# Re-slotting of the attention step: late probability transposes, the query-mask pieces on the vector engine, and the record handed to the expert phase

A Trainium2 kernel in raw Bass, reviewed for correctness before it was run.

## The reference

~~~python
import numpy as np
import jax
import jax.numpy as jnp
def _softmax(x, axis=-1):
    return jax.nn.softmax(x, axis=axis)
def _gelu(x):
    return jax.nn.gelu(x, approximate=True)
def _silu(x):
    return jax.nn.silu(x)
def _sigmoid(x):
    return jax.nn.sigmoid(x)
def _layernorm(x, axis=-1, eps=1e-05):
    m = jnp.mean(x, axis=axis, keepdims=True)
    v = jnp.var(x, axis=axis, keepdims=True)
    return (x - m) / jnp.sqrt(v + eps)
def _scatter_add(tgt, idx, src, axis=0):
    return tgt.at[idx].add(src)
def _segment_sum(src, seg, n):
    return jax.ops.segment_sum(src, seg, n)
kernel_name = 'mk_seq_postln_d1_jaxref_r8_28b925'
def setup_inputs(seed: int=0):
    np.random.seed(seed)
    _w = jnp.asarray
    def _L0_attn_setup():
        import math
        import jax, jax.numpy as jnp
        import numpy as np
        B, T, C, H = (8, 128, 128, 16)
        HD = C // H
        key = jax.random.key(seed)
        ks = jax.random.split(key, 7)
        return {'x': jax.random.normal(ks[0], (B, T, C), dtype=jnp.float32), 'Wattn': jax.random.normal(ks[1], (C, 3 * C), dtype=jnp.float32) * 0.02, 'battn': jax.random.normal(ks[2], (3 * C,), dtype=jnp.float32) * 0.02, 'Wproj': jax.random.normal(ks[3], (C, C), dtype=jnp.float32) * 0.02, 'bproj': jax.random.normal(ks[4], (C,), dtype=jnp.float32) * 0.02, 'embk': jax.random.normal(ks[5], (T, HD), dtype=jnp.float32) * 0.02, 'embv': jax.random.normal(ks[6], (T, HD), dtype=jnp.float32) * 0.02}
    _L0_attn_in = _L0_attn_setup()
    def _L0_ffn_setup():
        import jax, jax.numpy as jnp
        import numpy as np
        B, S, H, I, E_ROUTED, TOP_K = (8, 256, 128, 256, 8, 2)
        def _expert(x, Wg, Wu, Wd):
            return jax.nn.silu(x @ Wg.T) * (x @ Wu.T) @ Wd.T
        key = jax.random.key(seed)
        ks = jax.random.split(key, 9)
        s = 0.02
        return {'x': jax.random.normal(ks[0], (B, S, H), dtype=jnp.float32), 'Wg_s': jax.random.normal(ks[1], (I, H), dtype=jnp.float32) * s, 'Wu_s': jax.random.normal(ks[2], (I, H), dtype=jnp.float32) * s, 'Wd_s': jax.random.normal(ks[3], (H, I), dtype=jnp.float32) * s, 'Wg': jax.random.normal(ks[4], (E_ROUTED, I, H), dtype=jnp.float32) * s, 'Wu': jax.random.normal(ks[5], (E_ROUTED, I, H), dtype=jnp.float32) * s, 'Wd': jax.random.normal(ks[6], (E_ROUTED, H, I), dtype=jnp.float32) * s, 'Wr': jax.random.normal(ks[7], (E_ROUTED, H), dtype=jnp.float32) * s, 'rb': jnp.zeros((E_ROUTED,), dtype=jnp.float32)}
    _L0_ffn_in = _L0_ffn_setup()
    _d = {'L0_attn_x': _L0_attn_in['x'], 'L0_attn_Wattn': _L0_attn_in['Wattn'], 'L0_attn_battn': _L0_attn_in['battn'], 'L0_attn_Wproj': _L0_attn_in['Wproj'], 'L0_attn_bproj': _L0_attn_in['bproj'], 'L0_attn_embk': _L0_attn_in['embk'], 'L0_attn_embv': _L0_attn_in['embv'], 'L0_ffn_Wg_s': _L0_ffn_in['Wg_s'], 'L0_ffn_Wu_s': _L0_ffn_in['Wu_s'], 'L0_ffn_Wd_s': _L0_ffn_in['Wd_s'], 'L0_ffn_Wg': _L0_ffn_in['Wg'], 'L0_ffn_Wu': _L0_ffn_in['Wu'], 'L0_ffn_Wd': _L0_ffn_in['Wd'], 'L0_ffn_Wr': _L0_ffn_in['Wr'], 'L0_ffn_rb': _L0_ffn_in['rb']}
    _x0 = _d['L0_attn_x']
    _d['L0_attn_x'] = jax.random.normal(jax.random.fold_in(jax.random.key(seed), 1), (16, 256, 128), dtype=_x0.dtype)
    del _x0
    return _d
def reference(L0_attn_x, L0_attn_Wattn, L0_attn_battn, L0_attn_Wproj, L0_attn_bproj, L0_attn_embk, L0_attn_embv, L0_ffn_Wg_s, L0_ffn_Wu_s, L0_ffn_Wd_s, L0_ffn_Wg, L0_ffn_Wu, L0_ffn_Wd, L0_ffn_Wr, L0_ffn_rb):
    def _L0_attn_ref(x, Wattn, battn, Wproj, bproj, embk, embv):
        import math
        import jax, jax.numpy as jnp
        import numpy as np
        B, T, C, H = (8, 128, 128, 16)
        HD = C // H
        b, t, c = x.shape
        qkv = x @ Wattn + battn
        q, k, v = jnp.split(qkv, 3, axis=-1)
        q = q.reshape(b, t, H, HD).transpose(0, 2, 1, 3)
        k = k.reshape(b, t, H, HD).transpose(0, 2, 1, 3)
        v = v.reshape(b, t, H, HD).transpose(0, 2, 1, 3)
        idx = jnp.arange(t)
        rel = jnp.tril(idx[:, None] - idx[None, :])
        rk = embk[rel]
        rv = embv[rel]
        scale = 1.0 / math.sqrt(HD)
        att1 = jnp.einsum('bhtd,bhsd->bhts', q, k) * scale
        att2 = jnp.einsum('bhtd,tsd->bhts', q, rk)
        att = att1 + att2
        causal = idx[None, :] <= idx[:, None]
        att = jnp.where(causal[None, None], att, -jnp.inf)
        att = jax.nn.softmax(att, axis=-1)
        y1 = jnp.einsum('bhts,bhsd->bhtd', att, v)
        y2 = jnp.einsum('bhts,tsd->bhtd', att, rv)
        y = (y1 + y2).transpose(0, 2, 1, 3).reshape(b, t, c)
        return y @ Wproj + bproj
    def _L0_ffn_ref(x, Wg_s, Wu_s, Wd_s, Wg, Wu, Wd, Wr, rb):
        import jax, jax.numpy as jnp
        import numpy as np
        B, S, H, I, E_ROUTED, TOP_K = (8, 256, 128, 256, 8, 2)
        def _expert(x, Wg, Wu, Wd):
            return jax.nn.silu(x @ Wg.T) * (x @ Wu.T) @ Wd.T
        shared = _expert(x, Wg_s, Wu_s, Wd_s)
        logits = jnp.einsum('bsh,eh->bse', x, Wr) + rb
        probs = jax.nn.sigmoid(logits)
        scores, idx = jax.lax.top_k(probs, TOP_K)
        cw = (jax.nn.one_hot(idx, E_ROUTED, dtype=x.dtype) * scores[..., None]).sum(-2)
        out = shared
        for e in range(E_ROUTED):
            out = out + cw[..., e:e + 1] * _expert(x, Wg[e], Wu[e], Wd[e])
        return out
    x = L0_attn_x
    x = _layernorm(x + _L0_attn_ref(x, L0_attn_Wattn, L0_attn_battn, L0_attn_Wproj, L0_attn_bproj, L0_attn_embk, L0_attn_embv), axis=-1)
    x = _layernorm(x + _L0_ffn_ref(x, L0_ffn_Wg_s, L0_ffn_Wu_s, L0_ffn_Wd_s, L0_ffn_Wg, L0_ffn_Wu, L0_ffn_Wd, L0_ffn_Wr, L0_ffn_rb), axis=-1)
    return x
_drawn_inputs = setup_inputs
def setup_inputs(seed=0):
    import zlib
    import numpy as np
    out = dict(_drawn_inputs(seed))
    spreads = {'L0_ffn_rb': (0.0, 0.8)}
    factors = {'L0_attn_Wattn': 7.242,
     'L0_attn_battn': 8.0,
     'L0_attn_Wproj': 6.179,
     'L0_attn_bproj': 2.747,
     'L0_attn_embk': 8.0,
     'L0_attn_embv': 8.0,
     'L0_ffn_Wg_s': 6.703,
     'L0_ffn_Wu_s': 6.509,
     'L0_ffn_Wd_s': 6.449,
     'L0_ffn_Wg': 8.0,
     'L0_ffn_Wu': 8.0,
     'L0_ffn_Wd': 8.0,
     'L0_ffn_Wr': 8.0}
    for name, (base, spread) in spreads.items():
        noise = np.random.default_rng([zlib.crc32(name.encode()), seed]).standard_normal(out[name].shape)
        drawn = base * np.exp(spread * noise) if base else spread * noise
        out[name] = jnp.asarray(drawn.astype(out[name].dtype))
    for name, factor in factors.items():
        out[name] = (out[name] * factor).astype(out[name].dtype)
    return out
~~~

## The kernel before

This version passed the check below.

Parts that the change does not touch are left out, as marked.

~~~python
from contextlib import ExitStack
from types import SimpleNamespace
import concourse.bass as bass
from concourse import mybir
ALU = mybir.AluOpType
ACT = mybir.ActivationFunctionType
AX = mybir.AxisListType
F32 = mybir.dt.float32
F16 = mybir.dt.float16
BF16 = mybir.dt.bfloat16
P = 128
EPS = 1e-5
def attention_and_experts(nc, x, xT, Wqkv, bqk, bv, Wp, bp, ekrows, evrows, Wup, Wdn, WrT, rb,
                          ident_in, m8_in, mh_in, sel8_in, causal_in, tri_in, out):
    B, T, C = x.shape
    H = 16
    D = C // H
    REL = T - P
    G = T // 8
    PAIRS = G // 2
    SCALE = 1.0 / float(D) ** 0.5
    E1 = Wup.shape[2]
    E = E1 - 1
    I = Wup.shape[3]
    TILES = B * T // P
    assert C == P and T == 2 * P and D == 8 and I == 2 * P and REL == P
    outer = ExitStack()
    with outer:
        def sem(name):
            return outer.enter_context(nc.semaphore(name))
        def keep(name, shape, dt):
            return outer.enter_context(nc.sbuf_tensor(name, shape, dt))
        R = keep("R", [P, TILES, C], F32)
# ... lines 34 to 39 left out
        rb_bc = keep("rb_bc", [P, E], F32)
        ident = keep("ident", [P, P], F32)
        tri = keep("tri", [P, E, E], F32)
        z2 = keep("z2", [P, H, 8, 16], F32)
        yT1 = keep("yT1", [P, T], F32)
        yT2 = keep("yT2", [P, T], F32)
        den = keep("den", [P, T], F32)
        ysum = keep("ysum", [P, T], F32)
        rden = keep("rden", [P, T], F32)
        yT = keep("yT", [P, T], F32)
        xpb = keep("xpb", [P, 2, C], F32)
        rt = keep("rt", [P, 2, C], F32)
        lnst = keep("lnst", [P, 2, 6], F32)
        lnmv = keep("lnmv", [P, 2, 2], F32)
        lntmp = keep("lntmp", [P, 4, 2], F32)
        wp = keep("wp", [P, C], F32)
        y1d = [nc.dram_tensor(f"y1d{i}", [H, 2 * D, T], F32, kind="Internal").ap() for i in range(2)]
        y2d = [nc.dram_tensor(f"y2d{i}", [H, D, T], F32, kind="Internal").ap() for i in range(2)]
        y_spill = sem("y_spill")
        moe_weights_in = sem("moe_weights_in")
        w_split = sem("w_split")
        const_in = sem("const_in")
        att = ExitStack()
        with att:
            def sb(name, shape, dt):
                return att.enter_context(nc.sbuf_tensor(name, shape, dt))
# ... lines 66 to 76 left out
            ESW = T + 8
# ... lines 78 to 92 left out
            WB = [P * (g // (G // 2) + 1) for g in range(G)]
            PB = [sum(WB[:g]) for g in range(G)]
# ... lines 95 to 98 left out
            S = [att.enter_context(nc.psum_tensor(f"S{i}", [P, 512], F32)) for i in range(4)]
            TB = [att.enter_context(nc.psum_tensor(f"TB{i}", [P, 512], F32)) for i in range(3)]
            XB = att.enter_context(nc.psum_tensor("XB", [P, 512], F32))
            qd = [nc.dram_tensor(f"qd{i}", [2, D, H, T], F16, kind="Internal").ap() for i in range(2)]
# ... lines 103 to 126 left out
            y_ready = sem("y_ready")
            y_out_a = sem("y_out_a")
            y_out_v = sem("y_out_v")
            y_back = sem("y_back")
            ysum_done = sem("ysum_done")
            rden_done = sem("rden_done")
            qbdl_done = sem("qbdl_done")
            st_done = sem("st_done")
            ln_chain = sem("ln_chain")
            x1_done = sem("x1_done")
            xturn_ready = sem("xturn_ready")
            xh_done = sem("xh_done")
            xl_done = sem("xl_done")
            wup_in = sem("wup_in")
            yT_done = sem("yT_done")
            xpb_done = sem("xpb_done")
            proj_ready = sem("proj_ready")
            r_done = sem("r_done")
            ORDER = [15, 14, 13, 12, 11, 10, 1, 0, 9, 8, 3, 2, 7, 6, 5, 4]
            assert sorted(ORDER) == list(range(PAIRS))
            def bank(o, par):
                return S[(o + 2 * par) % 4]
            GROUPS = [(28, 1), (28, 0), (24, 1), (24, 0), (20, 1), (20, 0), (0, 0), (16, 1), (16, 0), (4, 0), (12, 0),
                      (8, 0)]
            SLOT = [3, 4, 5, 6, 7, 8, 9, 11, 12, 13, 15, None]
            NG = len(GROUPS)
            PT1_LAST = 7
            BY_ACT = [1, 3, 5, 6, 8, 10, 11]
            BY_DVE = [k for k in range(NG) if k not in BY_ACT]
            Y_ACT = [0, 2, 4]
            Y_DVE = [1, 3, 5]
            PIECES = 4
            GP = G // PIECES
            Y_SPILLS = 4 + 16
            def count(k, ks):
                return sum(1 for j in ks if j <= k)
            def y_out_wait(eng, n, k):
                if k in Y_ACT:
                    eng.wait_ge(y_out_a, n * len(Y_ACT) + count(k, Y_ACT))
                else:
                    eng.wait_ge(y_out_v, n * len(Y_DVE) + count(k, Y_DVE))
            def group_out_wait(eng, n, k):
                if k in BY_ACT:
                    eng.wait_ge(tr_out_a, n * len(BY_ACT) + count(k, BY_ACT))
                else:
                    eng.wait_ge(tr_out_v, n * len(BY_DVE) + count(k, BY_DVE))
            block = att.enter_context(nc.Block())
            @block.sync
            def _(sp):
                def load_xT(m, par):
                    sp.dma_start(xTb[par][:, :], xT[:, bass.ds(m * T, T)]).then_inc(xT_in[par], 16)
                def load_xb(n):
                    sp.dma_start(xb[:, :, :], x[bass.ds(n, 1), :, :].rearrange(
                        "o (i p) c -> p (o i) c", p=P)).then_inc(xb_in, 16)
                def spill_q(m, par):
                    sp.wait_ge(qlo_done, m + 1)
                    for a in range(2):
                        sp.dma_start(qd[par][a].rearrange("d h t -> h d t"), qs[:, a, :]).then_inc(q_spill, 16)
                def spread_q(m, par):
                    sp.wait_ge(q_spill, m * 32 + 32)
                    if not (isinstance(m, int) and m == 0):
                        sp.wait_ge(q2_done, m)
                    for a in range(2):
# ... lines 190 to 192 left out
                def spill_y1(n, par):
                    y_out_wait(sp, n, 0)
                    y_out_wait(sp, n, 1)
                    for hq in range(4):
                        sp.dma_start(y1d[par].rearrange("(j q) r t -> q r j t", q=4)[hq],
                                     z1[32 * hq:32 * hq + 2 * D, :, :]).then_inc(y_spill, 16)
                def spill_y2(n, par, half, rs):
                    if half == 0:
                        y_out_wait(sp, n, Y_ACT[-1])
                        y_out_wait(sp, n, Y_DVE[-1])
                    for r in rs:
                        row, tt = 64 * half + D * r, 7 - r
                        at = P * half + 16 * tt
                        sp.dma_start(y2d[par].rearrange("h d t -> d h t")[:, :, at:at + 16],
                                     z2[row:row + D, :, tt, :]).then_inc(y_spill, 16)
                def back_y(n, par):
                    sp.wait_ge(y_spill, (n + 1) * (16 * Y_SPILLS))
                    sp.wait_ge(yT_done, n + 1)
                    for dst, src in ((yT1, y1d[par][:, 0:D, :]), (den, y1d[par][:, D:2 * D, :]), (yT2, y2d[par])):
                        sp.dma_start(dst[:, :], src).then_inc(y_back, 16)
                def step(n, par, first=False, last=False):
# ... lines 214 to 235 left out
                for dst, src in ((mh, mh_in), (m8, m8_in), (ek32, ekrows), (sel8, sel8_in), (causal, causal_in),
                                 (ident, ident_in)):
                    sp.dma_start(dst[:, :], src).then_inc(const_in, 16)
                spill_q(0, 0)
# ... lines 240 to 246 left out
            def _(pool):
# ... lines 248 to 250 left out
                pool.dma_start(evw[:, :, :, :, :].rearrange("p b j r d -> p (b j r d)"), evrows).then_inc(late_in, 16)
                pool.dma_start(wp[:, :], Wp).then_inc(late_in, 16)
                pool.dma_start(wup32, Wup[:, 0, :, :]).then_inc(wup_in, 16)
                pool.dma_start(wr32[:, :], WrT).then_inc(moe_weights_in, 16)
# ... lines 255 to 265 left out
                def residual(n):
                    pool.wait_ge(xb_in, n * 16 + 16)
                    pool.wait_ge(r_done, n + 1)
                    nc.gpsimd.tensor_tensor(xpb[:, :, :], xb[:, :, :], bp_bc[:, :].unsqueeze(1).broadcast_to([P, 2, C]),
                                            ALU.add).then_inc(xpb_done, 1)
                mask_q_lo(1, 1)
# ... lines 272 to 295 left out
            def _(pe):
                def project_qk(m, par, halfm):
                    pe.wait_ge(xT_in[par], halfm * 16 + 16)
                    if not (isinstance(m, int) and m < 2):
                        pe.wait_ge(xl_done, m - 1)
                    nc.tensor.matmul(XB[:, 0:T], wqkv[:, 0:C], xTb[par][:, :], start=True, stop=True)
# ... lines 302 to 308 left out
                def project_out(n, m):
                    pe.wait_ge(yT_done, n + 2)
                    pe.wait_ge(v_done, m)
                    pe.wait_ge(xl_done, n + 1)
                    nc.tensor.matmul(XB[:, 0:C], yT[:, 0:P], wp[:, :], start=True, stop=True)
                    nc.tensor.matmul(XB[:, C:2 * C], yT[:, P:T], wp[:, :], start=True,
                                     stop=True).then_inc(proj_ready, 1)
                def turn_rows(n):
                    pe.wait_ge(x1_done, n + 1)
                    for i in range(2):
                        last = nc.tensor.transpose(XB[:, P * i:P * i + P], rt[:, i, :], ident[:, :])
                    last.then_inc(xturn_ready, 1)
                def scores(n, par, o, first):
# ... lines 322 to 341 left out
                    last.then_inc(score_ready, 1)
                def turn(n, k):
                    g0, blk = GROUPS[k]
                    done = 1 + max(ORDER.index(g0 // 2), ORDER.index(g0 // 2 + 1))
# ... lines 346 to 348 left out
                    for i in range(4):
                        at = PB[g0 + i] + P * blk
                        last = nc.tensor.transpose(TB[k % 3][:, P * i:P * i + P], prob[:, at:at + P],
                                                   ident[:, :])
                    last.then_inc(tr_ready, 1)
                def content(n, par, k, blk):
                    group_out_wait(pe, n, PT1_LAST)
                    if blk == 0:
# ... lines 357 to 359 left out
                    for jj in range(2):
                        for hq in range(4):
                            h = 4 * (2 * k + jj) + hq
                            o = bank(k, par)[32 * hq:32 * hq + 32, T * jj + P * blk:T * jj + T]
                            last = nc.tensor.matmul(o, v1[par][:, blk, h, :], src[:, :, h, :],
                                                    start=(jj == 0 and blk == 1), stop=(blk == 0),
                                                    skip_group_check=True, tile_position=(0, 32 * hq))
                    if blk == 0:
                        last.then_inc(y_ready, 1)
                def relative(n, par, loads):
                    if isinstance(n, int) and n == 0:
                        pe.wait_ge(late_in, LATE)
                    p0 = pt0[:, :].rearrange("p (b tt a h t) -> p b tt a h t", b=2, a=2, h=H, t=8)
                    p1 = pt1[:, :].rearrange("p (tt a h t) -> p tt a h t", a=2, h=H, t=8)
                    for k in loads:
                        if k >= 4:
                            y_out_wait(pe, n, k - 4)
                        for jj in range(4):
                            j = 4 * (k - 2) + jj
                            for half, blk in ((0, 0), (1, 0), (1, 1)):
                                lhs = evw[:, 1 - (half - blk), 15 - j, :, :].rearrange("p r d -> p (r d)")
                                src = p1[:, :, j // 8, :, j % 8] if blk else p0[:, half, :, j // 8, :, j % 8]
                                last = nc.tensor.matmul(bank(k, par)[64 * half:64 * half + 64, P * jj:P * jj + P], lhs, src,
                                                        start=(jj == 0 and blk == 0), stop=(half == blk),
                                                        skip_group_check=True, tile_position=(0, 64 * half))
                        last.then_inc(y_ready, 1)
                def step(n, par, halfm, first=False, last=False):
                    pe.wait_ge(qbd_done, n + 1)
                    pe.wait_ge(qbdl_done, n + 1)
                    pe.wait_ge(klo_done, n + 1)
                    pe.wait_ge(q2_done, n + 1)
                    pe.wait_ge(v_done, n + 1)
                    for o in range(PAIRS):
                        scores(n, par, o, first)
                        if o == 2 and not last:
                            project_qk(n + 1, 1 - par, halfm)
                        for k in range(NG):
                            if SLOT[k] == o:
                                turn(n, k)
                    content(n, par, 0, 1)
                    turn(n, NG - 1)
                    content(n, par, 1, 1)
                    if not last:
                        project_v(n + 1, 1 - par)
                    content(n, par, 0, 0)
                    content(n, par, 1, 0)
                    if not first:
                        project_out(n - 1, n + 1 if last else n + 2)
                    relative(n, par, range(2, 6))
                    if not first:
                        turn_rows(n - 1)
                pe.wait_ge(early_in, 48)
                project_qk(0, 0, 0)
                project_v(0, 0)
                pe.wait_ge(const_in, CONSTS)
                pe.wait_ge(ek_ready, 2)
                pe.wait_ge(zeroed, ZEROS)
                step(0, 0, 0, first=True)
                with pe.Fori(0, B // 2 - 1, 1) as i:
                    step(i * 2 + 1, 1, i + 1)
                    step(i * 2 + 2, 0, i + 1)
                step(B - 1, 1, 0, last=True)
            @block.scalar
            def _(act):
                def split_hi(m, par):
                    act.wait_ge(qk_ready, m + 1)
                    if not (isinstance(m, int) and m == 0):
                        act.wait_ge(qbd_done, m)
                        act.wait_ge(q_spill, m * 32)
                    nc.scalar.activation(qs[:, 0, :], XB[:, 0:T], ACT.Identity, bias=bqk_col[:, 0:1])
                    nc.scalar.activation(khi[par][:, :], XB[:, T:2 * T], ACT.Identity, bias=bks_col[:, 0:1],
                                         scale=SCALE).then_inc(hi_done, 1)
                def exps(n, par, o):
                    j = ORDER[o]
                    act.wait_ge(max_done, n * PAIRS + o + 1)
                    W2 = 16 * (j + 1)
                    for a in range(2):
                        g = 2 * j + a
                        last = nc.scalar.activation(prob[:, PB[g]:PB[g] + W2], bank(o, par)[:, 256 * a:256 * a + W2],
                                                    ACT.Exp, bias=nmax[:, g:g + 1])
                    last.then_inc(exp_done, 1)
                def turned(n, k):
                    g0, blk = GROUPS[k]
                    act.wait_ge(tr_ready, n * NG + k + 1)
                    dst = pt1[:, P * (g0 - G // 2):P * (g0 - G // 2) + 512] if blk else pt0[:, P * g0:P * g0 + 512]
                    nc.scalar.activation(dst, TB[k % 3][:, :], ACT.Copy).then_inc(tr_out_a, 1)
                def step(n, par, first=False, last=False):
                    for o in range(PAIRS):
                        exps(n, par, o)
                        if o == 2 and not last:
                            split_hi(n + 1, 1 - par)
                        for k in BY_ACT:
                            if SLOT[k] == o:
                                turned(n, k)
                    turned(n, NG - 1)
                    if not first:
                        act.wait_ge(y_spill, n * (16 * Y_SPILLS))
                    for k in Y_ACT:
                        act.wait_ge(y_ready, n * 6 + k + 1)
                        if k == 0:
                            nc.scalar.activation(z1[:, 0:2, :], bank(0, par)[:, :], ACT.Copy).then_inc(y_out_a, 1)
                        else:
                            j0 = 4 * (k - 2)
                            nc.scalar.activation(z2[:, :, :, j0:j0 + 4].rearrange("p h t j -> p j t h"),
                                                 bank(k, par)[:, :].rearrange("p (j t h) -> p j t h", j=4, t=8),
                                                 ACT.Copy).then_inc(y_out_a, 1)
                    if not first:
                        rows_hi(n - 1)
                def rows_hi(n):
                    act.wait_ge(xturn_ready, n + 1)
                    nc.scalar.activation(xTh[:, bass.ds(n * T, T)], XB[:, 0:T], ACT.Copy).then_inc(xh_done, 1)
                act.wait_ge(early_in, 48)
                act.wait_ge(bks_ready, 1)
                split_hi(0, 0)
                act.wait_ge(zeroed, ZEROS)
                step(0, 0, first=True)
                with act.Fori(0, B // 2 - 1, 1) as i:
                    step(i * 2 + 1, 1)
                    step(i * 2 + 2, 0)
                step(B - 1, 1, last=True)
            @block.vector
            def _(dve):
                def split_lo(m, par):
                    dve.wait_ge(hi_done, m + 1)
                    if not (isinstance(m, int) and m == 0):
                        dve.wait_ge(qbdl_done, m)
                    nc.vector.scalar_tensor_tensor(out=qs[:, 1, :], in0=XB[:, 0:T], scalar=bqk_col[:, 0:1],
                                                   in1=qs[:, 0, :], op0=ALU.add, op1=ALU.subtract).then_inc(qlo_done, 1)
                    if not (isinstance(m, int) and m == 0):
                        dve.wait_ge(klo_done, m)
                    nc.vector.tensor_scalar(kf[:, :], XB[:, T:2 * T], bqk_col[:, 1:2], SCALE, ALU.add,
# ... lines 491 to 494 left out
                def take_v(m, par):
                    dve.wait_ge(v_ready, m + 1)
                    nc.vector.tensor_tensor(v1[par][:, :, :, 0:D],
                                            XB[:, 0:2 * C].rearrange("p (b h d) -> p b h d", b=2, h=H),
                                            bv_bc[:, :].rearrange("p (h d) -> p h d", h=H).unsqueeze(1)
                                            .broadcast_to([P, 2, H, D]), ALU.add).then_inc(v_done, 1)
                def mask_q2(m, par, p):
                    dve.wait_ge(q2rep_in, (m + 1) * 32)
                    ins = nc.vector.tensor_tensor(q2[par][:, p * GP:p * GP + GP, :].rearrange("p g (h t) -> p g h t", h=H),
                                            q2rep[:, :, 8 * p * GP:8 * (p + 1) * GP].rearrange("p h (g t) -> p g h t", t=8),
                                            m8[:, :].rearrange("p (h t) -> p h t", h=H).unsqueeze(1)
                                            .broadcast_to([P, GP, H, 8]), ALU.mult)
                    if p == PIECES - 1:
                        ins.then_inc(q2_done, 1)
                def mask_q(m, par, p):
                    ins = nc.vector.tensor_tensor(qbd[par][:, 0, p * GP:p * GP + GP, :].rearrange("p g (h t) -> p g h t", h=H),
                                            qs[:, 0, 8 * p * GP:8 * (p + 1) * GP].rearrange("p (g t) -> p g t", t=8)
                                            .unsqueeze(2).broadcast_to([P, GP, H, 8]),
                                            mh[:, :].rearrange("p (h t) -> p h t", h=H).unsqueeze(1)
                                            .broadcast_to([P, GP, H, 8]), ALU.mult)
                    if p == PIECES - 1:
                        ins.then_inc(qbd_done, 1)
                def maxima(n, par, o):
# ... lines 518 to 520 left out
                    nc.vector.tensor_reduce(nmax[:, 2 * j:2 * j + 2],
                                            bank(o, par)[:, :].rearrange("p (a w) -> p a w", a=2)[:, :, 0:W2],
                                            AX.X, ALU.max, negate=True).then_inc(max_done, 1)
                def turned(n, k):
                    g0, blk = GROUPS[k]
                    dve.wait_ge(tr_ready, n * NG + k + 1)
                    dst = pt1[:, P * (g0 - G // 2):P * (g0 - G // 2) + 512] if blk else pt0[:, P * g0:P * g0 + 512]
                    nc.vector.tensor_copy(dst, TB[k % 3][:, :]).then_inc(tr_out_v, 1)
                def invert(n, half):
                    dve.wait_ge(y_back, n * 48 + 48)
                    nc.vector.reciprocal(rden[:, P * half:P * half + P], den[:, P * half:P * half + P]).then_inc(rden_done, 1)
                def normalise(n):
                    nc.vector.tensor_tensor(ysum[:, :], yT1[:, :], yT2[:, :], ALU.add).then_inc(ysum_done, 1)
                    dve.wait_ge(ysum_done, n + 1)
                    dve.wait_ge(rden_done, n * 2 + 2)
                    nc.vector.tensor_tensor(yT[:, :], ysum[:, :], rden[:, :], ALU.mult).then_inc(yT_done, 1)
                def residual(n):
                    dve.wait_ge(proj_ready, n + 1)
                    dve.wait_ge(xpb_done, n + 1)
                    nc.vector.tensor_tensor(rt[:, :, :], XB[:, 0:2 * C].rearrange("p (i c) -> p i c", i=2),
                                            xpb[:, :, :], ALU.add).then_inc(r_done, 1)
                def layer_norm(n):
                    dve.wait_ge(r_done, n + 2)
                    for stage in range(LN_STAGES):
                        normalise_rows(nc, dve, ln_chain, n * LN_STEPS(2), rt, 2, lnst, lnmv, lntmp, stage)
                    for i in range(2):
                        last = nc.vector.tensor_scalar(rt[:, i, :], rt[:, i, :], lnmv[:, i, 0:1], lntmp[:, 1, i:i + 1],
                                                       ALU.subtract, ALU.mult)
                    last.then_inc(x1_done, 1)
                def keep_rows(n):
                    dve.wait_ge(x1_done, n + 1)
                    dve.wait_ge(w_split, 4)
                    nc.vector.tensor_copy(R[:, bass.ds(n * 2, 2), :], rt[:, :, :]).then_inc(st_done, 1)
                def rows_lo(n):
                    dve.wait_ge(xh_done, n + 1)
                    nc.vector.tensor_tensor(xTl[:, bass.ds(n * T, T)], XB[:, 0:T], xTh[:, bass.ds(n * T, T)],
                                            ALU.subtract).then_inc(xl_done, 1)
                def take_y(n, par, k):
                    dve.wait_ge(y_ready, n * 6 + k + 1)
                    if k == 1:
                        nc.vector.tensor_copy(z1[:, 2:4, :], bank(1, par)[:, :].rearrange("p (j t) -> p j t", j=2)).then_inc(y_out_v, 1)
                    else:
                        j0 = 4 * (k - 2)
                        nc.vector.tensor_copy(z2[:, :, :, j0:j0 + 4].rearrange("p h t j -> p j t h"),
                                              bank(k, par)[:, :].rearrange("p (j t h) -> p j t h", j=4, t=8)).then_inc(y_out_v, 1)
                def step(n, par, first=False, last=False):
                    for o in range(PAIRS):
                        maxima(n, par, o)
                        if o == 3 and not last:
                            split_lo(n + 1, 1 - par)
                        if 4 <= o < 4 + PIECES and not last:
                            mask_q(n + 1, 1 - par, o - 4)
                        if 12 <= o < 12 + PIECES and not last:
                            mask_q2(n + 1, 1 - par, o - 12)
                        for k in BY_DVE:
                            if SLOT[k] == o:
                                turned(n, k)
                    if not first:
                        invert(n - 1, 0)
                    if not last:
                        take_v(n + 1, 1 - par)
                    if not first:
                        invert(n - 1, 1)
                        normalise(n - 1)
                        dve.wait_ge(y_spill, n * (16 * Y_SPILLS))
                    take_y(n, par, 1)
                    if not first:
                        residual(n - 1)
                        layer_norm(n - 1)
                    take_y(n, par, 3)
                    take_y(n, par, 5)
                    if not first:
                        keep_rows(n - 1)
                        rows_lo(n - 1)
                for par in range(2):
                    nc.vector.memset(v1[par][:, :, :, D:32], 1.0).then_inc(zeroed, 1)
                nc.vector.memset(ysum[:, :], 0.0).then_inc(r_done, 1)
                nc.vector.memset(rden[:, :], 0.0).then_inc(xl_done, 1)
                nc.vector.memset(yT[:, :], 0.0).then_inc(yT_done, 1)
                nc.vector.memset(ekl[64:P, :], 0.0).then_inc(zeroed, 1)
                dve.wait_ge(early_in, 48)
                nc.vector.tensor_scalar(bks_col[:, :], bqk_col[:, 1:2], SCALE, None, ALU.mult).then_inc(bks_ready, 1)
                split_lo(0, 0)
                take_v(0, 0)
                dve.wait_ge(const_in, CONSTS)
                for p in range(PIECES):
                    mask_q(0, 0, p)
                nc.vector.tensor_tensor(qbd[0][:, 1, :, :].rearrange("p g (h t) -> p g h t", h=H),
                                        qs[:, 1, :].rearrange("p (g t) -> p g t", t=8).unsqueeze(2)
                                        .broadcast_to([P, G, H, 8]),
                                        mh[:, :].rearrange("p (h t) -> p h t", h=H).unsqueeze(1)
                                        .broadcast_to([P, G, H, 8]), ALU.mult).then_inc(qbdl_done, 1)
                nc.vector.tensor_copy(ekh[:, :], ek32[:, :]).then_inc(ek_ready, 1)
                dve.wait_ge(ek_ready, 1)
                nc.vector.tensor_tensor(ekl[0:64, :], ek32[0:64, :], ekh[0:64, :], ALU.subtract).then_inc(ek_ready, 1)
                for p in range(PIECES):
                    mask_q2(0, 0, p)
                step(0, 0, first=True)
                with dve.Fori(0, B // 2 - 1, 1) as i:
                    step(i * 2 + 1, 1)
                    step(i * 2 + 2, 0)
                step(B - 1, 1, last=True)
        last = SimpleNamespace(y_spill=y_spill, y_spilled=16 * (Y_SPILLS * (B - 1) + 4), y1d=y1d[1], y2d=y2d[1], z2=z2,
                               yT1=yT1, yT2=yT2, den=den, ysum=ysum, rden=rden, yT=yT, wp=wp, xpb=xpb, rt=rt, lnst=lnst,
                               lnmv=lnmv, lntmp=lntmp, ident=ident, T=T)
        experts(nc, sem, last, E, E1, I, TILES, R, xTh, xTl, wuph, wupl, Wdn, wrh, wrl, rb_bc, tri, out)
CONSTS = 16 * 6
LATE = 16 * 3
ZEROS = 1 + 3
LN_STAGES = 4
def LN_STEPS(rows):
    return 2 * rows + 12
def normalise_rows(nc, dve, chain, base, src, rows, st, mv, tmp, stage):
    done = [0 if stage == 0 else 2 * rows + 3 * stage]
    def link(ins):
        done[0] += 1
        ins.then_inc(chain, 1)
    def linked(ins):
        link(ins)
        dve.wait_ge(chain, base + done[0])
    ve, r, t = tmp[:, 0, 0:rows], tmp[:, 1, 0:rows], tmp[:, 2, 0:rows]
    if stage == 0:
        for i in range(rows):
            link(nc.vector.bn_stats(st[:, i, :], src[:, i, :]))
        dve.wait_ge(chain, base + done[0])
        nc.vector.memset(tmp[:, 3, 0:1], 0.0)
        for i in range(rows):
            link(nc.vector.bn_aggr(mv[:, i, :], st[:, i, :]))
        dve.wait_ge(chain, base + done[0])
        I32 = mybir.dt.int32
        linked(nc.vector.tensor_scalar(ve, mv[:, :, 1], EPS, None, ALU.add))
        linked(nc.vector.tensor_scalar(t.bitcast(I32), ve.bitcast(I32), 1, None, ALU.logical_shift_right))
        linked(nc.vector.tensor_scalar(r.bitcast(I32), t.bitcast(I32), -1.0, float(0x5f3759df), ALU.mult, ALU.add))
        assert done[0] == 2 * rows + 3
    else:
# ... lines 656 to 658 left out
def experts(nc, sem, last, E, E1, I, TILES, R, xTh, xTl, wuph, wupl, Wdn, wrh, wrl, rb_bc, tri, out):
    C = P
    CH = 4
    NCH = TILES // CH
    TOK = CH * P
    T = last.T
    NL = TILES - T // P
    ctx = ExitStack()
    with ctx:
        def sb(name, shape, dt):
            return ctx.enter_context(nc.sbuf_tensor(name, shape, dt))
        def ps(name):
            return ctx.enter_context(nc.psum_tensor(name, [P, 512], F32))
# ... lines 672 to 674 left out
        wdnl = sb("wdnl", [P, E1, 2, C], F16)
        lnst = sb("lnst2", [P, CH, 6], F32)
        lnmv = sb("lnmv2", [P, CH, 2], F32)
        lntmp = sb("lntmp2", [P, 4, CH], F32)
        logit = sb("logit", [P, TILES, E], F32)
        pr = sb("pr", [P, TILES, E], F32)
# ... lines 681 to 689 left out
        GB = [ps(f"GB{i}") for i in range(2)]
        UB = [ps(f"UB{i}") for i in range(3)]
        DB = [ps(f"DB{i}") for i in range(2)]
        MX = ps("MX")
        LG = MX[:, T:T + TILES * E]
# ... lines 695 to 724 left out
        UNITS = 2 * E1
        SUMS = E1 * CH
        WPARTS = ((0, 2), (2, E1))
        assert E1 % 2 == 1 and UNITS % 6 == 0
        block = ctx.enter_context(nc.Block())
        @block.sync
        def _(sp):
# ... lines 732 to 734 left out
            D = last.y2d.shape[1]
            for half in range(2):
                for r in range(8):
                    row, tt = 64 * half + D * r, 7 - r
                    at = P * half + 16 * tt
                    sp.dma_start(last.y2d.rearrange("h d t -> d h t")[:, :, at:at + 16],
                                 last.z2[row:row + D, :, tt, :]).then_inc(last_spill, 16)
            sp.wait_ge(last.y_spill, last.y_spilled)
            sp.wait_ge(last_spill, 16 * 16)
            for dst, src in ((last.yT1, last.y1d[:, 0:D, :]), (last.den, last.y1d[:, D:2 * D, :]),
                             (last.yT2, last.y2d)):
                sp.dma_start(dst[:, :], src).then_inc(last_back, 16)
            with sp.Fori(0, NCH // 2, 1) as i:
# ... lines 748 to 753 left out
        def _(pe):
# ... lines 755 to 767 left out
            def down(c, e, par, first=False):
                pe.wait_ge(hi_done, c * UNITS + 2 * e + 2)
                pe.wait_ge(lo_done, c * UNITS + 2 * e + 2)
                if e >= 2 or not first:
                    pe.wait_ge(acc_done, c * SUMS + (e - 1) * CH)
                if first and e == 0:
                    pe.wait_ge(wdnl_done, 1)
                if first and e == WPARTS[1][0]:
                    pe.wait_ge(wdnl_done, 2)
                ew = e % E1
# ... lines 778 to 870 left out
        def _(dve):
# ... lines 872 to 895 left out
            def rank_experts(c, par):
                mine = prc[:, :, :].unsqueeze(3).broadcast_to([P, CH, E, E])
                other = prc[:, :, :].unsqueeze(2).broadcast_to([P, CH, E, E])
                dve.wait_ge(pr_done, 1 if isinstance(c, int) and c == 0 else 2)
                nc.vector.tensor_copy(prc[:, :, :], pr[:, bass.ds(c * CH, CH), :]).then_inc(rank_chain, 1)
                dve.wait_ge(rank_chain, c * 7 + 1)
# ... lines 902 to 916 left out
            def finish(c, par, stage):
# ... lines 918 to 922 left out
                for i in range(CH):
                    nc.vector.tensor_scalar(acc[par][:, i, :], acc[par][:, i, :], lnmv[:, i, 0:1],
                                            lntmp[:, 1, i:i + 1], ALU.subtract, ALU.mult).then_inc(fin_done, 1)
            def last_normalise():
                dve.wait_ge(last_back, 48)
                nc.vector.tensor_tensor(last.ysum[:, :], last.yT1[:, :], last.yT2[:, :], ALU.add).then_inc(last_chain, 1)
                nc.vector.reciprocal(last.rden[:, :], last.den[:, :]).then_inc(last_chain, 1)
                dve.wait_ge(last_chain, 2)
                nc.vector.tensor_tensor(last.yT[:, :], last.ysum[:, :], last.rden[:, :], ALU.mult).then_inc(last_y, 1)
            def last_layer_norm():
                dve.wait_ge(last_proj, 1)
                nc.vector.tensor_tensor(last.rt[:, :, :], MX[:, 0:2 * C].rearrange("p (i c) -> p i c", i=2),
                                        last.xpb[:, :, :], ALU.add).then_inc(last_r, 1)
                dve.wait_ge(last_r, 1)
                for stage in range(LN_STAGES):
                    normalise_rows(nc, dve, last_ln, 0, last.rt, 2, last.lnst, last.lnmv, last.lntmp, stage)
                for i in range(2):
                    nc.vector.tensor_scalar(last.rt[:, i, :], last.rt[:, i, :], last.lnmv[:, i, 0:1],
                                            last.lntmp[:, 1, i:i + 1], ALU.subtract, ALU.mult).then_inc(last_x1, 1)
            def last_rows():
                dve.wait_ge(last_x1, 2)
                nc.vector.tensor_copy(R[:, NL:TILES, :], last.rt[:, :, :]).then_inc(last_chain, 1)
                dve.wait_ge(last_xh, 1)
                nc.vector.tensor_tensor(xTl[:, P * NL:P * NL + T], MX[:, 0:T], xTh[:, P * NL:P * NL + T],
# ... lines 947 to 993 left out
def kernel(L0_attn_x, L0_attn_Wattn, L0_attn_battn, L0_attn_Wproj, L0_attn_bproj, L0_attn_embk,
# ... lines 995 to 1002 left out
    B, T, C = x.shape
    E = L0_ffn_Wr.shape[0]
# ... lines 1005 to 1008 left out
    ekrows = np.tile(f(L0_attn_embk)[dist, p[:64, None] % 8], (2, 1))
# ... lines 1010 to 1032 left out
    args = [nc.dram_tensor(f"in_{k}", a.shape, mybir.dt.from_np(a.dtype), kind="ExternalInput").ap()
            for k, a in arrays.items()]
    out = nc.dram_tensor("out_0", x.shape, F32, kind="ExternalOutput").ap()
# ... lines 1036 to 1039 left out
~~~

## The change

The change evens out the tail of each attention step. The transposes of group (12, 0) leave slot 15 and go between the two block-1 content passes, so the tensor engine can start on finished `pt1` data instead of waiting for late exponentials. The vector engine's `mask_q` and `mask_q2` pieces move to hand-picked slots so that they delay the row maxima less. A small `LastSequence` class replaces `SimpleNamespace` for the buffers that the expert phase takes over.

~~~diff
--- before.py
+++ after.py
@@ -1,6 +1,5 @@
 from contextlib import ExitStack
-from types import SimpleNamespace
 import concourse.bass as bass
 from concourse import mybir
 ALU = mybir.AluOpType
 ACT = mybir.ActivationFunctionType
@@ -147,16 +146,18 @@
             def bank(o, par):
                 return S[(o + 2 * par) % 4]
             GROUPS = [(28, 1), (28, 0), (24, 1), (24, 0), (20, 1), (20, 0), (0, 0), (16, 1), (16, 0), (4, 0), (12, 0),
                       (8, 0)]
-            SLOT = [3, 4, 5, 6, 7, 8, 9, 11, 12, 13, 15, None]
+            SLOT = [3, 4, 5, 6, 7, 8, 9, 11, 12, 13, None, None]
             NG = len(GROUPS)
             PT1_LAST = 7
             BY_ACT = [1, 3, 5, 6, 8, 10, 11]
             BY_DVE = [k for k in range(NG) if k not in BY_ACT]
             Y_ACT = [0, 2, 4]
             Y_DVE = [1, 3, 5]
             PIECES = 4
+            HI_SLOT = [5, 8, 10, 11]
+            Q2_SLOT = [12, 14, 15, 15]
             GP = G // PIECES
             Y_SPILLS = 4 + 16
             def count(k, ks):
                 return sum(1 for j in ks if j <= k)
@@ -396,10 +397,11 @@
                         for k in range(NG):
                             if SLOT[k] == o:
                                 turn(n, k)
                     content(n, par, 0, 1)
+                    turn(n, NG - 2)
+                    content(n, par, 1, 1)
                     turn(n, NG - 1)
-                    content(n, par, 1, 1)
                     if not last:
                         project_v(n + 1, 1 - par)
                     content(n, par, 0, 0)
                     content(n, par, 1, 0)
@@ -450,8 +452,9 @@
                             split_hi(n + 1, 1 - par)
                         for k in BY_ACT:
                             if SLOT[k] == o:
                                 turned(n, k)
+                    turned(n, NG - 2)
                     turned(n, NG - 1)
                     if not first:
                         act.wait_ge(y_spill, n * (16 * Y_SPILLS))
                     for k in Y_ACT:
@@ -567,12 +570,14 @@
                     for o in range(PAIRS):
                         maxima(n, par, o)
                         if o == 3 and not last:
                             split_lo(n + 1, 1 - par)
-                        if 4 <= o < 4 + PIECES and not last:
-                            mask_q(n + 1, 1 - par, o - 4)
-                        if 12 <= o < 12 + PIECES and not last:
-                            mask_q2(n + 1, 1 - par, o - 12)
+                        for p in range(PIECES):
+                            if HI_SLOT[p] == o and not last:
+                                mask_q(n + 1, 1 - par, p)
+                        for p in range(PIECES):
+                            if Q2_SLOT[p] == o and not last:
+                                mask_q2(n + 1, 1 - par, p)
                         for k in BY_DVE:
                             if SLOT[k] == o:
                                 turned(n, k)
                     if not first:
@@ -619,16 +624,20 @@
                 with dve.Fori(0, B // 2 - 1, 1) as i:
                     step(i * 2 + 1, 1)
                     step(i * 2 + 2, 0)
                 step(B - 1, 1, last=True)
-        last = SimpleNamespace(y_spill=y_spill, y_spilled=16 * (Y_SPILLS * (B - 1) + 4), y1d=y1d[1], y2d=y2d[1], z2=z2,
-                               yT1=yT1, yT2=yT2, den=den, ysum=ysum, rden=rden, yT=yT, wp=wp, xpb=xpb, rt=rt, lnst=lnst,
-                               lnmv=lnmv, lntmp=lntmp, ident=ident, T=T)
+        last = LastSequence(T, y1d[1], y2d[1], y_spill, 16 * (Y_SPILLS * (B - 1) + 4))
+        last.z2, last.yT1, last.yT2, last.den, last.ysum, last.rden, last.yT = z2, yT1, yT2, den, ysum, rden, yT
+        last.wp, last.xpb, last.rt, last.ident = wp, xpb, rt, ident
+        last.lnst, last.lnmv, last.lntmp = lnst, lnmv, lntmp
         experts(nc, sem, last, E, E1, I, TILES, R, xTh, xTl, wuph, wupl, Wdn, wrh, wrl, rb_bc, tri, out)
 CONSTS = 16 * 6
 LATE = 16 * 3
 ZEROS = 1 + 3
 LN_STAGES = 4
+class LastSequence:
+    def __init__(self, T, y1d, y2d, y_spill, y_spilled):
+        self.T, self.y1d, self.y2d, self.y_spill, self.y_spilled = T, y1d, y2d, y_spill, y_spilled
 def LN_STEPS(rows):
     return 2 * rows + 12
 def normalise_rows(nc, dve, chain, base, src, rows, st, mv, tmp, stage):
     done = [0 if stage == 0 else 2 * rows + 3 * stage]
~~~

## The check

The check is the build for the chip, then a run in the instruction-level simulator with its race detector on. The run must end, and the outputs must be finite and agree with the reference within bounds. The ways it can end:

A. it passes
B. a data race: two accesses to the same memory (SBUF, PSUM or DRAM) that nothing orders, a PSUM bank conflict among them
C. a semaphore race: a wait that different increments can meet, or an increment or clear that is not ordered with a wait and can change what the wait sees
D. deadlock or hang: instructions wait on each other for ever, whether the build finds the cycle, the simulator stops, or the run times out
E. NaN or inf turns up in an output or on the way
F. wrong values: finite, but they differ from the reference by more than the check allows
G. a read of memory that was never written or still holds another tile's data, or an access out of bounds
H. the build refuses the kernel: no space, an operand or instruction that the hardware rules do not allow, or a check of the builder such as low-precision accumulation
I. the chip stops the program with an error

## The review, before the run

**Score banks reused by `content` (highest risk).** `bank(o, par)` is `S[(o + 2 * par) % 4]`, so scores o=12 and `content(n, par, 0, 1)` share a bank. So do o=13 and `content(n, par, 1, 1)`. DVE `maxima` and ACT `exps` read the scores, and PE then overwrites them. PE must therefore have seen `exp_done >= 16n+13` before the first content pass and `16n+14` before the second.

Before the change:
- `turn(n, 10)` ran in slot 15. Group (12, 0) needs pairs 6 and 7, at `ORDER` positions 13 and 12, so `done` = 14.
- PE thus waited for exps 0..13 ahead of `content(n, par, 0, 1)`. This also freed the bank, though nothing in `content` says so.
- `turn(n, 11)` with `done` = 16 covered the second pass.

After the change, these waits precede `content(n, par, 0, 1)`:
- `scores` o=15 reuses the bank of o=11, so it needs `16n+12`. Its body is not shown; this is the natural wait.
- `turn(n, 9)`, group (4, 0), has pairs 2 and 3 at positions 11 and 10, so `done` = 12.
- Three TB banks rotate, so turns 8 and 9 need groups 5 and 6 evacuated. ACT does those in slots 8 and 9, before `exps(12)`.
- `group_out_wait(pe, n, PT1_LAST)` waits for group 7, which DVE copies in slot 11, before `maxima(12)`.

None of these reaches exp 12, or even `maxima(12)`. ACT's `turned(8)` does follow `exps(12)`, but PE first needs group 8 for `turn(n, 11)`, which comes later. PE can therefore issue the `start=True` matmuls of `content(n, par, 0, 1)` into a bank that DVE and ACT are still reading.

The timing makes overlap likely. DVE's slot 11 is `maxima(11)`, then `mask_q` piece 3, then `turned(7)`, and next comes `maxima(12)`. The event that releases PE's group-7 wait is the one just before DVE starts reading the contested bank. Moving `HI_SLOT[3]` to 11 delays `maxima(12)` further.

The Trainium skill, "PSUM — Partial Sum Buffer", says two engines on the same bank and quadrant must be ordered by semaphores. The content pass covers all four quadrants, in columns P..T and T+P..2T. With W2 = 128, the o=12 scores occupy columns 0..127 and 256..383, so the bytes may be disjoint from block 1. The bank × quadrant rule still applies.

The second pass is safe: `turn(n, 10)` now precedes it and supplies exactly `16n+14`. The banks of o=14 and o=15 are next written by `relative`, after `turn(n, 11)`.

**Group order and counts.** PE's turn order stays 0..11. ACT still runs `turned(10)` and `turned(11)` after `exps(15)`. `tr_ready` gains 12 per step and `tr_out_a` 7, as before. No waiting cycle appears: exp 14 does not depend on `content(0, 1)`.

**`mask_q`.** Pieces run at o=5, 8, 10, 11, after `split_lo` at o=3 has waited on `hi_done`. There is one `qbd_done` per step, on piece 3. `split_hi` of the next sequence waits on `qbd_done` before rewriting `qs`, and PE waits at its step start. Safe.

**`mask_q2`.** Pieces run at o=12, 14, 15, 15, each behind `q2rep_in`. `q2_done` fires once, on the last piece, before PE's next step and the next `spread_q`. Safe.

**`pt0`, `pt1`.** `content(0, 1)` needs groups 0, 2, 4 and 7, all DVE copies, covered by count 4. Block 0 keeps its unshown waits; groups 10 and 11 are both on ACT, in order.

**`LastSequence`.** Every field of the old namespace is set, including `ident`, `wp`, `T` and `y_spilled`. The class is resolved at call time.

**Numerics, shapes, initialisation.** No arithmetic, shape or allocation changes.

Least trusted place: `content(n, par, 0, 1)` directly after `scores` o=15, with no `exp_done` wait of 13. An extra wait in the unshown lines of `scores`, `turn` or `content` would close it.

A 9%, B 82%, C 1%, D 1%, E 1%, F 4%, G 1%, H 0.5%, I 0.5%.

Forecast: B

## The result

The version failed with a data race.

~~~text
PsumBankConflict: PSUM bank conflict (core 0): PE WRITE(S0) and the earlier DVE READ(S0) both use PSUM bank 0, partitions 0-31, and nothing orders them: the earlier instruction is DVE instruction #46 and engine PE is only synchronized with DVE instructions through #45. Two engines may not access one 2048-byte PSUM bank within the same 32-partition quadrant at the same time, reads included and whether or not their bytes overlap (here partitions 0-127 on DVE and 0-31 on PE): the bank is one single-ported RAM per partition and the hardware does not arbitrate. On trn2 the NEFF runs to completion and NRT reports TRAINIUM_NC_ERROR_TYPE_PSUM_COLLISION (NRT_EXEC_COMPLETED_WITH_ERR, code 1004), a colliding read can return corrupted data and a colliding Activation or DVE write is mostly dropped; measured for every pairing of a PE write, an Activation read or write and a DVE read or write in one block, clean across quadrants and across banks. Order the two with a semaphore wait, or put them on different banks. (neuron-cc's scheduler fences such pairs, in a pass concourse does not run; Tile serializes the accesses to each PSUM bank.)
Prior Instruction I-2562 : DVE TensorReduce wait:S[score_ready]>=13 out=[dt.float32@nmax_set+14:[[32, 128], [1, 2]]] in=[dt.float32@S0_set:[[512, 128], [256, 2], [1, 128]]] op=AluOpType.max axis=AxisListType.X negate=True  update:S[max_done]++1
Current Instruction I-615 :  PE Matmult wait:S[tr_out_v]>=4 out=[dt.float32@S0_set+128:[[512, 32], [1, 128]]] in=[dt.float32@pt1_set:[[2048, 128], [128, 16], [1, 8]], dt.float32@v1_0_set+512:[[1024, 128], [1, 32]]] start_tensor_calc=True stop_tensor_calc=False tile_size=(128, 32) tile_position=(0, 0) 
~~~

## The repair

A later version passed the same check. Against the failing version:

~~~diff
--- before.py
+++ after.py
@@ -141,19 +141,19 @@
             xpb_done = sem("xpb_done")
             proj_ready = sem("proj_ready")
             r_done = sem("r_done")
             ORDER = [15, 14, 13, 12, 11, 10, 1, 0, 9, 8, 3, 2, 7, 6, 5, 4]
             assert sorted(ORDER) == list(range(PAIRS))
             def bank(o, par):
                 return S[(o + 2 * par) % 4]
             GROUPS = [(28, 1), (28, 0), (24, 1), (24, 0), (20, 1), (20, 0), (0, 0), (16, 1), (16, 0), (4, 0), (12, 0),
                       (8, 0)]
-            SLOT = [3, 4, 5, 6, 7, 8, 9, 11, 12, 13, None, None]
+            SLOT = [3, 4, 5, 6, 7, 8, 9, 11, 12, 13, 15, None]
             NG = len(GROUPS)
             PT1_LAST = 7
             BY_ACT = [1, 3, 5, 6, 8, 10, 11]
             BY_DVE = [k for k in range(NG) if k not in BY_ACT]
             Y_ACT = [0, 2, 4]
             Y_DVE = [1, 3, 5]
             PIECES = 4
             HI_SLOT = [5, 8, 10, 11]
             Q2_SLOT = [12, 14, 15, 15]
@@ -392,21 +392,20 @@
                     pe.wait_ge(v_done, n + 1)
                     for o in range(PAIRS):
                         scores(n, par, o, first)
                         if o == 2 and not last:
                             project_qk(n + 1, 1 - par, halfm)
                         for k in range(NG):
                             if SLOT[k] == o:
                                 turn(n, k)
                     content(n, par, 0, 1)
-                    turn(n, NG - 2)
+                    turn(n, NG - 1)
                     content(n, par, 1, 1)
-                    turn(n, NG - 1)
                     if not last:
                         project_v(n + 1, 1 - par)
                     content(n, par, 0, 0)
                     content(n, par, 1, 0)
                     if not first:
                         project_out(n - 1, n + 1 if last else n + 2)
                     relative(n, par, range(2, 6))
                     if not first:
                         turn_rows(n - 1)
@@ -447,19 +446,18 @@
                     nc.scalar.activation(dst, TB[k % 3][:, :], ACT.Copy).then_inc(tr_out_a, 1)
                 def step(n, par, first=False, last=False):
                     for o in range(PAIRS):
                         exps(n, par, o)
                         if o == 2 and not last:
                             split_hi(n + 1, 1 - par)
                         for k in BY_ACT:
                             if SLOT[k] == o:
                                 turned(n, k)
-                    turned(n, NG - 2)
                     turned(n, NG - 1)
                     if not first:
                         act.wait_ge(y_spill, n * (16 * Y_SPILLS))
                     for k in Y_ACT:
                         act.wait_ge(y_ready, n * 6 + k + 1)
                         if k == 0:
                             nc.scalar.activation(z1[:, 0:2, :], bank(0, par)[:, :], ACT.Copy).then_inc(y_out_a, 1)
                         else:
                             j0 = 4 * (k - 2)
~~~

## Which parts matter

Each of these was run through the same check:

- only the part of the repair at lines 150 to 150 (from `SLOT = [3, 4, 5, 6, 7, 8, 9, 11, 12, 13, None, None]`) of the failing version: failed with a data race ("PsumBankConflict: PSUM bank conflict (core 0): Activation READ(TB1) and the earlier PE WRITE(TB1) both use PSUM bank 5, partitions 0-31, and nothing orders them: the earlier instruction is PE instruction #254 and engine Activation is only synchronized with PE instructions through #242. Two engines may not access one 2048-byte PSUM bank within the same 32-partition quadrant at the same time, reads included and whether or not their bytes overlap (here partitions 0-127 on PE and 0-127 on Activation): the bank is one single-ported RAM per partition and the h")
- only the part of the repair at lines 401 to 403 (from `turn(n, NG - 2)`) of the failing version: failed with a data race, as before
- only the part of the repair at lines 456 to 456 (from `turned(n, NG - 2)`) of the failing version: failed with a data race, as before
- the repair without its part at lines 150 to 150 (from `SLOT = [3, 4, 5, 6, 7, 8, 9, 11, 12, 13, None, None]`) of the failing version: failed with a data race, as before
- the repair without its part at lines 401 to 403 (from `turn(n, NG - 2)`) of the failing version: failed with a data race ("PsumBankConflict: PSUM bank conflict (core 0): Activation READ(TB1) and the earlier PE WRITE(TB1) both use PSUM bank 5, partitions 0-31, and nothing orders them: the earlier instruction is PE instruction #254 and engine Activation is only synchronized with PE instructions through #242. Two engines may not access one 2048-byte PSUM bank within the same 32-partition quadrant at the same time, reads included and whether or not their bytes overlap (here partitions 0-127 on PE and 0-127 on Activation): the bank is one single-ported RAM per partition and the h")
- the repair without its part at lines 456 to 456 (from `turned(n, NG - 2)`) of the failing version: failed with a data race ("RaceCondition: Single-core race (core 0) / WRITE(pt0) without proper synchronization with prior op WRITE(pt0) which is Activation instruction #42, but this WRITE is only synchronized with Activation instructions through #37. / Prior Instruction I-2099 : ACT Activation wait:S[tr_ready]>=11 out=[dt.float32@pt0_set+1536:[[4096, 128], [1, 512]]] in=[dt.float32@TB1_set:[[512, 128], [1, 512]], 0, 1, 0] func=ActivationFunctionType.Copy  update:S[tr_out_a]++1")

## Why

**The fault.** `bank(o, par)` is `S[(o + 2 * par) % 4]`. The scores of o=12 and the pass `content(n, par, 0, 1)` therefore share a bank. For n=0, par=0 it is `S0`.

DVE reads the o=12 scores in `maxima`, then ACT reads them in `exps`. PE then overwrites columns of the same bank. The shown part of `content` holds no wait for those reads on its block-1 path, only `group_out_wait(pe, n, PT1_LAST)`.

Before the change the order came from a neighbour. `SLOT` put group 10, `(12, 0)`, in slot 15. Its pairs 6 and 7 stand at positions 13 and 12 of `ORDER`, so `done` is 14. A PE wait for 14 exponentials implies that `maxima(12)` and `exps(12)` are finished. The wait line itself is left out; `done` and the outcome support this reading.

The change set `SLOT[10]` to `None` and placed `turn(n, NG - 2)` after `content(n, par, 0, 1)`. The last turn before that pass is then turn 9, whose `done` is 12.

**The message, counted out.**
- The prior instruction writes `nmax_set+14`. `ORDER[12]` is 7 and 2·7 = 14, and its wait is `score_ready` >= 13. It is `maxima` at n=0, o=12.
- The PE matmul waits on `tr_out_v` >= 4. `BY_DVE` is [0, 2, 4, 7, 9], so `count(7, BY_DVE)` is 4. Its output `S0_set+128` is the first matmul of `content(0, 0, 0, 1)`.
- The fourth `tr_out_v` increment is `turned(7)` in slot 11. The next work in DVE code order is `maxima(12)`. That fits "only synchronized with DVE instructions through #45", with the read as #46.

DVE reads columns 0–127 and 256–383, while block 1 writes 128–255 and 384–511. The bytes are disjoint, but the bank and partitions are shared.

**The repair.** It puts group 10 back in slot 15 and restores `turn(n, NG - 1)` between the two block-1 passes. This brings back a real order between the reads and the write, so it cures the fault. The order remains a side effect of the turn schedule, and nothing in the shown part of `content` states it.

The three edits express one move and must go together.
- Without the `SLOT` edit, the conflict stays as before.
- With `SLOT` alone, or without the PE edit, PE issues turn 10 twice, and the tool reports ACT `READ(TB1)` against PE `WRITE(TB1)`.
- Without the ACT edit, ACT runs `turned(10)` twice, and the tool reports an unordered second write of `pt0`. The quoted prior write at `pt0_set+1536` is P·12, with `tr_ready` >= 11.

`HI_SLOT`, `Q2_SLOT` and `LastSequence` are unchanged in the passing version, so they are not the cause.

**Not settled.** A smaller candidate cure that keeps the move is `pe.wait_ge(exp_done, n * PAIRS + 13)` before `content(n, par, 0, 1)` (not run). The same matmul also looks unordered against the ACT reads of `exps(12)`, but the tool stopped at the DVE read. Whether the moved schedule hides a later fault was not run.

## On a chip

By the Trainium skill page "PSUM — Partial Sum Buffer", a PE write and a DVE or ACT read that meet in one bank and quadrant raise a collision error with status 1004. The colliding read can return wrong data even at disjoint columns, so row maxima or probabilities could be corrupted. Whether the two would in fact overlap in time here depends on engine timing, and no run on a chip is shown.

## The review in hindsight

The review was right in letter and place. The deciding step was to list the waits standing before `content(n, par, 0, 1)` and work out how far each reaches on ACT or DVE: `done` = 12 for turn 9, and the group-7 copy in slot 11 for `group_out_wait`. It then compared these with the 13 exponentials that the shared bank needs. Of its conclusion that "None of these reaches exp 12, or even `maxima(12)`", the tool reported the `maxima(12)` part; it stopped before any report on the exponentials. It also foresaw that disjoint columns would not excuse the pair.

One weak sentence is "Moving `HI_SLOT[3]` to 11 delays `maxima(12)` further." In slot 11 the piece runs before `turned(7)`, so it holds back the increment that releases PE as well as `maxima(12)` and adds no work between the two. The passing version keeps `HI_SLOT` unchanged. The review used the sentence for timing alone, and the missing order does not depend on where the mask pieces stand.

## What to carry to other kernels

When an instruction is moved later, list what its wait covered for the instructions that used to follow it, and check each reused PSUM bank against the waits that remain, with counts. Order a write to a bank against every other engine's accesses to the same bank and quadrant, the readers of its previous contents included; disjoint columns do not help. Where one schedule table drives several engines, change the table and each engine's hand-placed calls together: each partial repair here failed the check.
